# A change to a kernel

A Trainium2 kernel in raw Bass. Each change is traced through the code before it is run; then its result is given, and at the end why.

## The inputs

The reference program's inputs, by name, type and shape:

~~~text
x: float32 [8, 56, 128]
ctx_1024: float32 [8, 1500, 128]
L0_xattn_sa_ln_g: float32 [128]
L0_xattn_sa_ln_b: float32 [128]
L0_xattn_sa_in_w: float32 [384, 128]
L0_xattn_sa_in_b: float32 [384]
L0_xattn_sa_out_w: float32 [128, 128]
L0_xattn_sa_out_b: float32 [128]
L0_xattn_ca_q_ln_g: float32 [128]
L0_xattn_ca_q_ln_b: float32 [128]
L0_xattn_ca_kv_ln_g: float32 [128]
L0_xattn_ca_kv_ln_b: float32 [128]
L0_xattn_ca_in_w: float32 [384, 128]
L0_xattn_ca_in_b: float32 [384]
L0_xattn_ca_out_w: float32 [128, 128]
L0_xattn_ca_out_b: float32 [128]
L0_xattn_moe_ln_g: float32 [128]
L0_xattn_moe_ln_b: float32 [128]
L0_xattn_router_w: float32 [8, 128]
L0_xattn_router_b: float32 [8]
L0_xattn_e_fc1_w: float32 [8, 512, 128]
L0_xattn_e_fc1_b: float32 [8, 512]
L0_xattn_e_fc2_w: float32 [8, 128, 512]
L0_xattn_e_fc2_b: float32 [8, 128]
L1_xattn_Wq: float32 [128, 128]
L1_xattn_bq: float32 [128]
L1_xattn_Wk: float32 [128, 128]
L1_xattn_bk: float32 [128]
L1_xattn_Wv: float32 [128, 128]
L1_xattn_bv: float32 [128]
L1_xattn_Wo: float32 [128, 128]
L1_xattn_bo: float32 [128]
L1_xattn_ln_gamma: float32 [128]
L1_xattn_ln_beta: float32 [128]
~~~

## The kernel

This version passes the check below. Parts that the changes do not touch are left out, as marked.

~~~python
from contextlib import ExitStack
import numpy as np
import concourse.bass as bass
from concourse import mybir
ALU = mybir.AluOpType
ACT = mybir.ActivationFunctionType
AX = mybir.AxisListType
F32 = mybir.dt.float32
BF16 = mybir.dt.bfloat16
B, L, D, T = 8, 56, 128, 1500
H, DH = 16, 8
E, DFF = 8, 512
EPS = 1e-5
N = B * L
TT, TP = 4, 112
PAIRS = H // 2
PR = 2 * DH
K_PART = (0, 0, 0, 1, 1, 2)
Q_PART = (0, 1, 2, 0, 1, 0)
TERMS = len(K_PART)
SROWS = TERMS * PR
MROWS = 2
KROWS = SROWS + MROWS
PC = 2 * L
KC = 125
NCH = T // KC
STEPS = NCH
HSTEP = STEPS // 2
TPAD = KC * (NCH - 1) + 128
THIRD = T // 3
CPT = NCH // 3
VW = 9
VCOLS = 160
SCALE = float(DH) ** -0.5
TILES = PAIRS * 3
CPE = DFF // D
WB = 3
N_LN = 5
RB0, TRI0 = 3 * D, 3 * D + E
K_STEP, BACK_STEP, V_STEP, FORTH_STEP, CTX_STEP = 0, 3, 4, 7, STEPS - 3
Q2_STEP, Q1_STEP = 1, 10
START_TILES = 18
def spread_tiles(own, per):
    tiles = [(0, j) for j in range(TILES - own, TILES)] + [(1, j) for j in range(TILES)]
    assert sum(per) == len(tiles)
    return [tiles[sum(per[:k]):sum(per[:k + 1])] for k in range(STEPS)]
STEP_TILES = spread_tiles(0, (3, 3, 3, 2, 2, 2, 2, 2, 1, 1, 2, 1))
OWN_MX_STEP, NEXT_MX_STEP = 1, 6
FIRST_TILES = spread_tiles(TILES - START_TILES, (3, 3, 3, 3, 2, 2, 2, 3, 2, 2, 2, 3))
FIRST_OWN_MX_STEP, FIRST_NEXT_MX_STEP = 3, 8
SA_STEPS = B + 4
SA_PIECES = {1: (("t", 0, 0), ("t", 0, 1)), 2: (("t", 0, 2), ("k", 0, 0)), 3: (("k", 0, 1), ("k", 0, 2)),
             5: (("t", 1, 0),), 6: (("t", 1, 1),), 7: (("t", 1, 2),)}
class Unit:
    def __init__(self, s, it, c):
        self.s, self.it, self.c = s, it, c
        self.par = c % 2
        self.u = c if it is None else it * 2 + c
    def __add__(self, d):
        return Unit(self.s, self.it, self.c + d)
    def exists(self):
        return self.it is not None or 0 <= self.c < B
    def first(self):
        return self.it is None and self.c == 0
    def tiles(self, k):
        if not (self + 1).exists():
            return []
        return FIRST_TILES[k] if self.first() else STEP_TILES[k]
    def mx_steps(self):
        return (FIRST_OWN_MX_STEP, FIRST_NEXT_MX_STEP) if self.first() else (OWN_MX_STEP, NEXT_MX_STEP)
    def count(self, per, off):
        base = (B * self.s + self.c) * per + off
        return base if self.it is None else self.it * (2 * per) + base
    def pass_par_count(self, per, off):
        base = self.c // 2 * per + off
        return base if self.it is None else self.it * per + base
    def par_count(self, per, off):
        base = (B // 2 * self.s + self.c // 2) * per + off
        return base if self.it is None else self.it * per + base
def wait(eng, sem, value):
    if not isinstance(value, int) or value > 0:
        eng.wait_ge(sem, value)
def run_windows(eng, s, window):
    window(Unit(s, None, 0))
    with eng.Fori(0, 2) as it:
        window(Unit(s, it, 1))
        window(Unit(s, it, 2))
    for u in range(5, B):
        window(Unit(s, None, u))
def build_kernel(nc, x_in, ctx_in, ctxT_in, watt_in, vec_in, rows_in, rwT_in, w1T_in, w2T_in, b2_in,
                 ident_in, mask_in, out):
    with ExitStack() as ctx:
        def sb(name, shape, dt=F32):
            return ctx.enter_context(nc.sbuf_tensor(name, shape, dt))
        def sem(name):
            return ctx.enter_context(nc.semaphore(name))
        ST = ctx.enter_context(nc.psum_tensor("ST", [128, 2, 2, 512], F32))
        SM = ctx.enter_context(nc.psum_tensor("SM", [128, 2, 512], F32))
        PO = ctx.enter_context(nc.psum_tensor("PO", [128, 512], F32))
        MI = ctx.enter_context(nc.psum_tensor("MI", [128, 512], F32))
        MX = [ST[0:MROWS * 4, k % 2, 0, 4 * PC:4 * PC + L].bitcast(BF16) for k in (NEXT_MX_STEP, OWN_MX_STEP)]
        OT = ST[:, FORTH_STEP % 2, 1, 4 * PC:4 * PC + L]
# ... lines 103 to 108 left out
        b2 = sb("b2", [E, 128])
        xt = sb("xt", [TP, TT, D])
        xn = sb("xn", [TP, TT, D])
        hT = sb("hT", [128, N])
        xstat = sb("xstat", [TP, TT, 6])
        xmv = sb("xmv", [TP, TT, 2])
        xvar = sb("xvar", [TP, TT])
        xrstd = sb("xrstd", [TP, TT])
        half_neg = sb("half_neg", [128, 16])
        ones_rows = sb("ones_rows", [MROWS, TPAD], BF16)
        ones_row = sb("ones_row", [1, TP])
        qf = sb("qf", [128, N])
        qr = sb("qr", [128, N])
        qsplit = sb("qsplit", [128, 3, N], BF16)
        qall = sb("qall", [SROWS, PAIRS, N], BF16)
        qst = [sb(f"qst{i}", [KROWS, PAIRS, PC], BF16) for i in range(2)]
        kf = sb("kf", [128, T])
        kr = sb("kr", [128, T])
        ksplit = [sb(f"ksplit{i}", [128, 3, T], BF16) for i in range(2)]
# ... lines 128 to 135 left out
        PT = sb("PT", [128, 2, 2, 4 * PC])
# ... lines 137 to 154 left out
        thr = sb("thr", [128, 2, 4])
        lg = sb("lg", [TP, TT, E])
        cmp = qbd[0:TP].rearrange("p s h q -> p (s h q)")[:, 0:2 * TT * E * E].rearrange(
            "p (s t e f) -> p s t e f", s=2, t=TT, e=E)
        rank = sb("rank", [TP, TT, E])
        top = sb("top", [TP, 3, TT])
        gates = sb("gates", [TP, TT, E])
        gT = sb("gT", [E, N])
        moe = sb("moe", [128, 4 * DFF + CPE * N])
        w1s = [moe[:, DFF * i:DFF * (i + 1)] for i in range(2)]
        w2s = [moe[:, DFF * (2 + i):DFF * (3 + i)].rearrange("f (c d) -> f c d", d=D) for i in range(2)]
        h1 = moe[:, 4 * DFF:].rearrange("f (c n) -> f c n", c=CPE)
        K_BANKS = (MI, ST[:, 0, 0], ST[:, 0, 1])
        def tile_bank(j, banks):
            if j % banks < banks - 2:
                return ST[0:PC, 1, j % banks, 0:THIRD]
            return SM[0:PC, j % 2, 0:THIRD]
        def bias_q(layer):
            return vec[:, WB * layer:WB * layer + 1]
        def bias_k(layer):
            return vec[:, WB * layer + 1:WB * layer + 2]
        def bias_v(layer):
            return vec[:, WB * layer + 2:WB * layer + 3]
        def ln_vec(n, which):
            at = 3 * WB + 2 * n + which
            return vec[:, at:at + 1]
        LN_SA, LN_CAQ, LN_CAKV, LN_MOE, LN_L1 = range(N_LN)
        X_LN = (LN_SA, LN_CAQ, LN_MOE, LN_L1)
# ... lines 183 to 203 left out
        wabs_ready, gam_full, gam_ready, thr_ready, tern1, tern2, tern3, wq_ready = (
            sem("wabs_ready"), sem("gam_full"), sem("gam_ready"), sem("thr_ready"), sem("tern1"), sem("tern2"),
            sem("tern3"), sem("wq_ready"))
# ... lines 207 to 219 left out
        rt_full, lg_ready, cmp_ready, rank_ready, top_ready, gexp_in, gexp_done, gate_step, gates_ready = (
            sem("rt_full"), sem("lg_ready"), sem("cmp_ready"), sem("rank_ready"), sem("top_ready"),
            sem("gexp_in"), sem("gexp_done"), sem("gate_step"), sem("gates_ready"))
        gt_full, gT_ready, b2_full, b2_added = sem("gt_full"), sem("gT_ready"), sem("b2_full"), sem("b2_added")
        fc1_full, gelu_done, fc2_step, expert_added = (
            sem("fc1_full"), sem("gelu_done"), sem("fc2_step"), sem("expert_added"))
# ... lines 226 to 228 left out
        def _(sp):
# ... lines 230 to 233 left out
            def load_ctx(n):
                if n.it is not None or n.c >= 2:
                    sp.wait_ge(xt_full, (n + -2).count(3, 3))
                src = ctx_in[bass.ds(n.u, 1)].rearrange("a (p c) d -> (a p) c d", c=NCH)
                sp.dma_start(cx[n.par][:], src).then_inc(ld_ctx[n.par], 16)
            def load_xT(n):
                sp.wait_ge(vp_full, (n + -2).count(3, 3))
                src = ctxT_in[bass.ds(n.u, 1)].rearrange("a d t -> (a d) t")
                sp.dma_start(xT[n.par][:], src).then_inc(ld_xT[n.par], 16)
# ... lines 243 to 248 left out
            def load_expert(e, j):
                sp.dma_start(w1s[j], w1T_in[bass.ds(e, 1)].rearrange("a i f -> (a i) f")).then_inc(ld_exp[j], 16)
                sp.dma_start(w2s[j], w2T_in[bass.ds(e, 1)].rearrange("a f c d -> (a f) c d")).then_inc(ld_exp[j], 16)
            def load_qall(n):
                sp.wait_ge(qsplit_ready, n + 1)
                for t in range(TERMS):
                    sp.dma_start(qall[t * PR:(t + 1) * PR], qsplit[:, Q_PART[t], :]).then_inc(qall_loaded, 16)
            sp.wait_ge(padded, 1)
            for stack in kst:
                width = stack.shape[2]
                sp.dma_start(stack[SROWS:KROWS], ones_rows[:, 0:width].unsqueeze(1).broadcast_to(
                    [MROWS, PAIRS, width])).then_inc(ld_ones, 16)
            def restack(n, half):
                split = n.count(3, 3) if n.it is None else sp.to_reg(n.count(3, 3))
                if n.s or n.it is not None or n.c >= 2:
                    sp.wait_ge(st_full, (n + -2).count(STEPS, HSTEP * (half + 1)))
                sp.wait_ge(k3_done, split)
                for t in range(TERMS):
                    sp.dma_start(kst[n.par][t * PR:(t + 1) * PR, 4 * half:4 * half + 4, 0:T],
                                 ksplit[n.par][64 * half:64 * half + 64, K_PART[t], :]
                                 ).then_inc(kst_loaded[half][n.par], 16)
            def shift(n, half):
                sp.wait_ge(mx_evac, n.count(2, half + 1))
                sp.dma_start(qst[n.par][SROWS:KROWS, 4 * half:4 * half + 4, :], mrow[:, half, :]
                             ).then_inc(shift_loaded[half][n.par], 16)
            def window(n):
                if n.s == 0 and (n + 3).exists():
                    load_ctx(n + 3)
                if (n + 1).exists():
                    restack(n + 1, 1)
                shift(n, 1)
                if (n + 2).exists():
                    restack(n + 2, 0)
                if (n + 1).exists():
                    shift(n + 1, 0)
                if n.s == 1 and (n + 3).exists():
                    load_xT(n + 3)
            u0, u1 = Unit(0, None, 0), Unit(0, None, 1)
            load_ctx(Unit(0, None, 2))
            restack(u0, 0)
            restack(u0, 1)
            load_expert(0, 0)
            load_expert(1, 1)
            load_qall(0)
            restack(u1, 0)
            shift(u0, 0)
            run_windows(sp, 0, window)
            v0 = Unit(1, None, 0)
            load_xT(v0)
            load_xT(v0 + 1)
            restack(v0, 0)
            restack(v0, 1)
            sp.wait_ge(fc2_step, CPE)
            load_expert(2, 0)
            sp.wait_ge(fc2_step, 2 * CPE)
            load_expert(3, 1)
            with sp.Fori(1, 3) as it:
                for j in range(2):
                    sp.wait_ge(fc2_step, it * (2 * CPE) + (j + 1) * CPE)
                    load_expert(it * 2 + (j + 2), j)
            load_qall(1)
            load_xT(v0 + 2)
            restack(v0 + 1, 0)
            shift(v0, 0)
            run_windows(sp, 1, window)
            sp.wait_ge(x_added, 3)
            sp.dma_start(out.rearrange("(t p) d -> p t d", p=TP), xt[:]).then_inc(stored, 16)
            sp.wait_ge(stored, 16)
        @block.gpsimd
        def _(pool):
            nc.gpsimd.memset(half_neg[:], -0.5)
            nc.gpsimd.memset(mean_w[:], 1.0 / (D * D))
            nc.gpsimd.memset(ones_rows[:], 1.0)
            nc.gpsimd.memset(ones_row[:], 1.0)
            for s in range(2):
                last = nc.gpsimd.memset(kst[s][0:SROWS, :, T:TPAD], 0.0)
            last.then_inc(padded, 1)
            def spread_q(b):
                pool.wait_ge(sa_q, 1)
                wait(pool, sa_sm_full, b - 1)
                nc.gpsimd.tensor_tensor(
                    qbd[:, b % 2], q_sa[:, L * b:L * (b + 1)].unsqueeze(1).broadcast_to([128, H, L]),
                    mask[:, 0:H].unsqueeze(2).broadcast_to([128, H, L]), ALU.mult).then_inc(sa_qbd, 1)
            def token_rstd(n):
                pool.wait_ge(xvar_ready, n + 1)
                nc.gpsimd.tensor_tensor(xrstd[:], xvar[:], half_neg[0:TP, 0:TT], ALU.pow).then_inc(xrstd_ready, 1)
            def ctx_rstd(n):
                pool.wait_ge(cvar_ready, n.count(1, 1))
                nc.gpsimd.tensor_tensor(crstd[:], cvar[:], half_neg[0:KC, 0:NCH], ALU.pow).then_inc(crstd_ready, 1)
            def k_rest(n, i):
                wait(pool, k3_done, n.count(3, i - 2))
                pool.wait_ge(k_evac, n.count(6, 2 * i + 2))
                c = slice(THIRD * i, THIRD * (i + 1))
                nc.gpsimd.tensor_tensor(kr[:, c], kf[:, c], ksplit[n.par][:, 0, c], ALU.subtract).then_inc(kr_done, 1)
            def k_third_part(n, i):
                pool.wait_ge(k2_done, n.count(3, i + 1))
                c = slice(THIRD * i, THIRD * (i + 1))
                nc.gpsimd.tensor_tensor(ksplit[n.par][:, 2, c], kr[:, c], ksplit[n.par][:, 1, c],
                                        ALU.subtract).then_inc(k3_done, 1)
            def k_parts(n, ln_unit):
                k_rest(n, 0)
                k_rest(n, 1)
                k_third_part(n, 0)
                k_rest(n, 2)
                k_third_part(n, 1)
                k_third_part(n, 2)
                if ln_unit is not None:
                    ctx_rstd(ln_unit)
            def window(n):
                ln_unit = n + 3 if n.s == 0 and (n + 3).exists() else None
                if (n + 2).exists():
                    k_parts(n + 2, ln_unit)
            pool.wait_ge(padded, 1)
            token_rstd(0)
            u0, u1 = Unit(0, None, 0), Unit(0, None, 1)
            pool.wait_ge(ld_mask, 16)
            spread_q(0)
            spread_q(1)
            for i in range(SA_STEPS):
# ... lines 368 to 375 left out
                for kind, unit, third in SA_PIECES.get(i - 1, ()):
                    if kind == "k":
                        k_rest(u0, third)
                for kind, unit, third in SA_PIECES.get(i - 3, ()):
                    if kind == "k":
                        k_third_part(u0, third)
            token_rstd(1)
            k_parts(u1, None)
            run_windows(pool, 0, window)
            token_rstd(2)
            v0 = Unit(1, None, 0)
            k_parts(v0, None)
            token_rstd(3)
            k_parts(v0 + 1, None)
            run_windows(pool, 1, window)
        @block.scalar
        def _(act):
            def evac_sa_v():
                for i in range(2):
                    act.wait_ge(sa_vp_full, i + 1)
                    if i == 0:
                        act.wait_ge(v_ones, 1)
                    dst = vaug_sa[:, 4 * i:4 * i + 4, 0:H * VW].rearrange("k b (h c) -> k b h c", c=VW)[:, :, :, 0:DH]
                    nc.scalar.activation(dst, ST[0:L, 0, i].rearrange("k (b h c) -> k b h c", b=4, c=DH),
                                         ACT.Copy).then_inc(sa_v_evac, 1)
            def evac_xT(n, thirds=range(3)):
                for i in thirds:
                    act.wait_ge(xt_full, n.count(3, i + 1))
                    if i == 0 and (n.it is not None or n.c >= 2):
                        act.wait_ge(vp_full, (n + -2).count(3, 3))
                    nc.scalar.activation(xT[n.par][:, THIRD * i:THIRD * (i + 1)], MI[:, 0:THIRD], ACT.Identity,
                                         bias=ln_vec(LN_CAKV, 1), scale=ln_vec(LN_CAKV, 0)).then_inc(xt_evac, 1)
            def evac_k(n, i, bank=MI):
                act.wait_ge(kp_full, n.count(3, i + 1))
                if i == 0:
                    for half in range(2):
                        wait(act, kst_loaded[half][n.par], n.par_count(16 * TERMS, 0))
                wait(act, kr_done, n.count(3, i - 2))
                c = slice(THIRD * i, THIRD * (i + 1))
                nc.scalar.activation(kf[:, c], bank[:, 0:THIRD], ACT.Identity, bias=bias_k(n.s + 1)).then_inc(k_evac, 1)
                nc.scalar.activation(ksplit[n.par][:, 0, c], bank[:, 0:THIRD], ACT.Identity,
                                     bias=bias_k(n.s + 1)).then_inc(k_evac, 1)
            def evac_v(n, i):
                act.wait_ge(vp_full, n.count(3, i + 1))
                if i == 0:
                    if n.s == 0 and n.it is None and n.c < 2:
                        act.wait_ge(v_ones, 1)
                    else:
                        act.wait_ge(pv_done, (n + -2).count(STEPS, STEPS))
                dst = vaug[n.par][:, CPT * i:CPT * (i + 1), 0:H * VW].rearrange(
                    "k b (h c) -> k b h c", c=VW)[:, :, :, 0:DH]
                nc.scalar.activation(dst, MI[0:KC, :].rearrange("k (b h c) -> k b h c", b=CPT, c=DH),
                                     ACT.Copy).then_inc(v_evac, 1)
            def evac_mx(n, half):
                act.wait_ge(mx_full, n.count(2, half + 1))
                prev = n + -1
                if n.s or n.it is not None or n.c >= 1:
                    act.wait_ge(shift_loaded[half][prev.par], prev.par_count(16, 16))
                nc.scalar.activation(mrow[:, half, :], MX[half], ACT.Copy
                                     ).then_inc(mx_evac, 1)
            def exp_step(n, k):
                act.wait_ge(st_full, n.count(STEPS, k + 1))
                wait(act, pv_done, n.count(STEPS, k - 1))
                nc.scalar.activation(PT[:, k % 2], ST[:, k % 2, :, 0:4 * PC], ACT.Exp, scale=SCALE
                                     ).then_inc(exp_done, 1)
            def evac_po(n):
                act.wait_ge(pv_done, n.count(STEPS, STEPS))
                nc.scalar.activation(po[:], PO[:, 0:2 * PC], ACT.Copy).then_inc(po_evac, 1)
            def evac_on(n):
                act.wait_ge(ld_vec, 16)
                act.wait_ge(ont_full, n.count(1, 1))
                nc.scalar.activation(attnT[:, bass.ds(n.u * L, L)], OT, ACT.Identity,
                                     bias=bias_v(n.s + 1)).then_inc(ont_evac, 1)
# ... lines 449 to 466 left out
            def start_pass(s):
                first = Unit(s, None, 0)
                for i in range(3):
                    evac_v(first, i)
                if s == 0:
                    evac_xT(first + 2, (0, 1))
                evac_mx(first, 0)
                if s == 0:
                    evac_xT(first + 2, (2,))
            def finish_pass(s):
                last = Unit(s, None, B - 1)
                evac_po(last)
                evac_on(last)
# ... lines 480 to 486 left out
            def evac_piece(kind, unit, third):
                n = Unit(0, None, unit)
                if kind == "t":
                    evac_xT(n, (third,))
                else:
                    evac_k(n, third)
            for i in range(SA_STEPS):
# ... lines 494 to 501 left out
                if 0 <= i - 1 < B:
                    b = i - 1
                    act.wait_ge(sa_tp_full, b + 1)
                    wait(act, sa_pv, b - 1)
                    nc.scalar.activation(PT[0:L, b % 2], ST[0:L, b % 2, :, 0:4 * PC], ACT.Copy).then_inc(sa_pt, 1)
                if i < B:
                    act.wait_ge(sa_sub, i + 1)
                    nc.scalar.activation(p_sa[:, i % 2], p_sa[:, i % 2], ACT.Exp, scale=SCALE).then_inc(sa_exp, 1)
                if 0 <= i - 2 < B:
                    b = i - 2
# ... lines 512 to 515 left out
                    evac_piece(*pieces[1])
            for i in range(3):
                evac_k(u1, i, K_BANKS[i])
            start_pass(0)
            run_windows(act, 0, window)
            finish_pass(0)
            v0 = Unit(1, None, 0)
            for i in range(3):
                evac_k(v0, i, K_BANKS[i])
            act.wait_ge(gexp_in, 1)
            nc.scalar.activation(gates[:], lg[:], ACT.Exp).then_inc(gexp_done, 1)
            def gelus(it):
                for i in range(2 * CPE):
                    act.wait_ge(ld_vec, 16)
                    act.wait_ge(fc1_full, it * (2 * CPE) + (i + 1))
                    if not isinstance(it, int) or i >= CPE:
                        act.wait_ge(fc2_step, it * (2 * CPE) + (i + 1 - CPE))
                    c = i % CPE
                    nc.scalar.activation(h1[:, c], ST[:, c // 2, c % 2, 0:N], ACT.Gelu,
                                         bias=vec[:, bass.ds(it * (2 * CPE) + (B1_AT + i), 1)]).then_inc(gelu_done, 1)
            gelus(0)
            with act.Fori(1, E // 2) as it:
# ... lines 538 to 544 left out
        def _(dve):
            def token_ln(n):
                if n == 0:
                    dve.wait_ge(ld_x, 32)
                elif n == 3:
                    dve.wait_ge(expert_added, E)
                else:
                    dve.wait_ge(x_added, n)
                for t in range(TT):
                    last = nc.vector.bn_stats(xstat[:, t], xt[:, t])
                last.then_inc(xstat_ready, 1)
                dve.wait_ge(xstat_ready, n + 1)
                for t in range(TT):
                    last = nc.vector.bn_aggr(xmv[:, t], xstat[:, t])
                last.then_inc(xmv_ready, 1)
                dve.wait_ge(xmv_ready, n + 1)
                nc.vector.tensor_scalar(xvar[:], xmv[:, :, 1], EPS, None, ALU.add).then_inc(xvar_ready, 1)
                dve.wait_ge(xrstd_ready, n + 1)
                for t in range(TT):
                    last = nc.vector.tensor_scalar(xn[:, t], xt[:, t], xmv[:, t, 0:1], xrstd[:, t:t + 1],
                                                   ALU.subtract, ALU.mult)
                last.then_inc(xn_ready, 1)
            def token_gain(n):
                dve.wait_ge(lnt_full, n + 1)
                if n == 0:
                    dve.wait_ge(ld_vec, 16)
                nc.vector.tensor_scalar(hT[:], SM[:, 0, 0:N], ln_vec(X_LN[n], 0), ln_vec(X_LN[n], 1),
                                        ALU.mult, ALU.add).then_inc(hT_ready, 1)
# ... lines 573 to 585 left out
            def ctx_stats(n, chunks):
                if chunks[0] == 0:
                    dve.wait_ge(ld_ctx[n.par], n.par_count(16, 16))
                for c in chunks:
                    last = nc.vector.bn_stats(cstat[:, c], cx[n.par][:, c])
                if chunks[-1] == NCH - 1:
                    last.then_inc(cstat_ready, 1)
            def ctx_aggregate(n):
                for c in range(NCH):
                    last = nc.vector.bn_aggr(cmv[:, c], cstat[:, c])
                last.then_inc(cmv_ready, 1)
                dve.wait_ge(cmv_ready, n.count(1, 1))
                nc.vector.tensor_scalar(cvar[:], cmv[:, :, 1], EPS, None, ALU.add).then_inc(cvar_ready, 1)
            def ctx_normalise(n, thirds=range(3)):
                dve.wait_ge(crstd_ready, n.count(1, 1))
                for i in thirds:
                    for c in range(CPT * i, CPT * (i + 1)):
                        last = nc.vector.tensor_scalar(cx[n.par][:, c], cx[n.par][:, c], cmv[:, c, 0:1],
                                                       crstd[:, c:c + 1], ALU.subtract, ALU.mult)
                    last.then_inc(cn_ready, 1)
            def k_second_part(n, i):
                dve.wait_ge(kr_done, n.count(3, i + 1))
                c = slice(THIRD * i, THIRD * (i + 1))
                nc.vector.tensor_copy(ksplit[n.par][:, 1, c], kr[:, c]).then_inc(k2_done, 1)
            def reduce_tile(n, j, banks=2):
                dve.wait_ge(sm_full, n.count(TILES, j + 1))
                nc.vector.tensor_reduce(mxp[:, j // 3, j % 3:j % 3 + 1], tile_bank(j, banks), AX.X,
                                        ALU.max).then_inc(sm_red, 1)
            def max_parts(n, half):
                dve.wait_ge(sm_red, n.count(TILES, TILES // 2 * (half + 1)))
                nc.vector.tensor_reduce(nmx[:], mxp[:, 4 * half:4 * half + 4], AX.X, ALU.max, negate=True
                                        ).then_inc(nmx_ready, 1)
                wait(dve, mx_full, n.count(2, half))
                dve.wait_ge(nmx_ready, n.count(2, half + 1))
                nc.vector.tensor_copy(mparts[:, 0], nmx[:]).then_inc(m1_ready, 1)
                dve.wait_ge(m1_ready, n.count(2, half + 1))
                nc.vector.tensor_tensor(mparts[:, 1], nmx[:], mparts[:, 0], ALU.subtract).then_inc(mparts_ready, 1)
            def place_q(n, half):
                if n.it is None and n.c == 0 and half == 0:
                    dve.wait_ge(qall_loaded, 16 * TERMS * (n.s + 1))
                if n.s or n.it is not None or n.c >= 2:
                    dve.wait_ge(st_full, (n + -2).count(STEPS, HSTEP * (half + 1)))
                pairs = slice(4 * half, 4 * half + 4)
                for hh in range(2):
                    last = nc.vector.tensor_scalar(
                        qst[n.par][0:SROWS, pairs, L * hh:L * (hh + 1)], qall[:, pairs, bass.ds(n.u * L, L)],
                        mask[0:SROWS, H + hh:H + hh + 1], None, ALU.mult)
                last.then_inc(qst_ready, 1)
            def normalise(bank, full, rden_sem, done, full_at, rden_at, par):
                dve.wait_ge(full, full_at)
                heads = bank[0:L].rearrange("q (h x) -> q h x", x=32)
                nc.vector.reciprocal(rden[:], heads[:, :, DH]).then_inc(rden_sem, 1)
                dve.wait_ge(rden_sem, rden_at)
                nc.vector.tensor_tensor(on[:, par], heads[:, :, 0:DH],
                                        rden[:].unsqueeze(2).broadcast_to([L, H, DH]), ALU.mult).then_inc(done, 1)
            def normalise_unit(n):
                normalise(MI, pot_full, rden_ready, norm_done, n.count(1, 1), n.count(1, 1), n.par)
            def add_projection(n):
                dve.wait_ge(op_full, n + 1)
                nc.vector.tensor_tensor(xt[:], xt[:], PO[0:TP, :].rearrange("p (t d) -> p t d", t=TT), ALU.add
                                        ).then_inc(x_added, 1)
            def window(n):
# ... lines 648 to 651 left out
                for k in range(STEPS):
                    tiles = n.tiles(k)
                    if tiles:
                        if k == 5 and ln_unit is not None:
                            dve.wait_ge(cstat_ready, ln_unit.count(1, 1))
                        reduce_tile(n + tiles[0][0], tiles[0][1])
                        if k == 0 and not n.first():
# ... lines 659 to 691 left out
            dve.wait_ge(sa_qp_full, 1)
            nc.vector.tensor_scalar(q_sa[:], MI[:, 0:N], bias_q(0), None, ALU.add).then_inc(sa_q, 1)
            dve.wait_ge(cstat_ready, u0.count(1, 1))
            ctx_aggregate(u0)
            nc.vector.tensor_reduce(wabs[:], watt[:, 2], AX.X, ALU.add, apply_absolute_value=True
                                    ).then_inc(wabs_ready, 1)
            for i in range(SA_STEPS):
# ... lines 699 to 713 left out
                if i == 0:
                    dve.wait_ge(gam_full, 1)
                    nc.vector.tensor_copy(gam[:], MI[:, 0:4]).then_inc(gam_ready, 1)
                    ctx_normalise(u0, (0, 1))
                if i == 1:
                    ctx_normalise(u0, (2,))
                    ctx_stats(u1, every)
                if i == 2:
                    dve.wait_ge(cstat_ready, u1.count(1, 1))
                    ctx_aggregate(u1)
                if i == 4:
# ... lines 725 to 729 left out
                if i == 7:
                    dve.wait_ge(cstat_ready, (u0 + 2).count(1, 1))
                    ctx_aggregate(u0 + 2)
                if i in (9, 10, 11):
# ... lines 734 to 753 left out
            dve.wait_ge(tern3, 1)
            nc.vector.tensor_tensor(watt[:, 2], watt[:, 2], wt[:, 1], ALU.add).then_inc(wq_ready, 1)
            def start_pass(s):
                first = Unit(s, None, 0)
                place_q(first, 0)
                place_q(first, 1)
                for j in range(START_TILES):
                    reduce_tile(first, j, banks=4)
                    if j == START_TILES - 2:
                        place_q(first + 1, 0)
                    if j in (1, 4, 7):
                        k_second_part(first + 1, j // 3)
                    if j == TILES // 2 - 1:
                        max_parts(first, 0)
            def finish_pass(s):
                normalise_unit(Unit(s, None, B - 1))
                add_projection(s + 1)
            start_pass(0)
            run_windows(dve, 0, window)
            finish_pass(0)
            v0 = Unit(1, None, 0)
            token_ln(2)
            token_gain(2)
            dve.wait_ge(ld_rows, 48)
            dve.wait_ge(rt_full, 1)
            rb = rows[:, RB0:RB0 + E].unsqueeze(1).broadcast_to([TP, TT, E])
            nc.vector.tensor_tensor(lg[:], SM[0:TP, 1, 0:TT * E].rearrange("p (t e) -> p t e", t=TT), rb, ALU.add
                                    ).then_inc(lg_ready, 1)
            dve.wait_ge(lg_ready, 1)
            mine = lg[:].unsqueeze(3).broadcast_to([TP, TT, E, E])
            other = lg[:].unsqueeze(2).broadcast_to([TP, TT, E, E])
            tri = rows[:, TRI0:TRI0 + E * E].unsqueeze(1).broadcast_to([TP, TT, E * E])
            nc.vector.tensor_tensor(cmp[:, 0], other, mine, ALU.is_gt)
            nc.vector.tensor_tensor(cmp[:, 1], other, mine, ALU.is_equal)
            nc.vector.tensor_reduce(top[:, 0], lg[:], AX.X, ALU.max).then_inc(cmp_ready, 1)
            dve.wait_ge(cmp_ready, 1)
            eq = cmp[:, 1].rearrange("p t e f -> p t (e f)")
# ... lines 791 to 796 left out
            nc.vector.tensor_tensor(lg[:], lg[:], top[:, 0].unsqueeze(2).broadcast_to([TP, TT, E]), ALU.subtract
                                    ).then_inc(gexp_in, 1)
            dve.wait_ge(gexp_in, 1)
            nc.vector.tensor_scalar(rank[:], rank[:], 1.5, None, ALU.is_lt).then_inc(rank_ready, 1)
            dve.wait_ge(gexp_done, 1)
            dve.wait_ge(rank_ready, 1)
            nc.vector.tensor_tensor(gates[:], gates[:], rank[:], ALU.mult).then_inc(gate_step, 1)
            dve.wait_ge(gate_step, 1)
            nc.vector.tensor_reduce(top[:, 1], gates[:], AX.X, ALU.add).then_inc(gate_step, 1)
            dve.wait_ge(gate_step, 2)
            nc.vector.reciprocal(top[:, 2], top[:, 1]).then_inc(gate_step, 1)
            dve.wait_ge(gate_step, 3)
            nc.vector.tensor_tensor(gates[:], gates[:], top[:, 2].unsqueeze(2).broadcast_to([TP, TT, E]), ALU.mult
                                    ).then_inc(gates_ready, 1)
            for i in range(3):
                k_second_part(v0, i)
            def add_experts(it):
                for j in range(2):
                    dve.wait_ge(fc2_step, it * (2 * CPE) + (j + 1) * CPE)
                    wait(dve, expert_added, it * 2 + j)
                    for t in range(TT):
                        last = nc.vector.scalar_tensor_tensor(
                            out=xt[:, t], in0=SM[0:TP, j, D * t:D * (t + 1)], scalar=gates[:, t, bass.ds(it * 2 + j, 1)],
                            in1=xt[:, t], op0=ALU.mult, op1=ALU.add)
                    last.then_inc(expert_added, 1)
            add_experts(0)
            dve.wait_ge(gt_full, 1)
            nc.vector.tensor_copy(gT[:], MI[0:E, 0:N]).then_inc(gT_ready, 1)
            dve.wait_ge(b2_full, 1)
            dve.wait_ge(expert_added, 2)
            nc.vector.tensor_tensor(xt[:], xt[:], MI[0:TP, :].rearrange("p (t d) -> p t d", t=TT), ALU.add
                                    ).then_inc(b2_added, 1)
            dve.wait_ge(b2_added, 1)
            with dve.Fori(1, E // 2) as it:
                add_experts(it)
# ... lines 832 to 838 left out
        def _(pe):
            mm = nc.tensor.matmul
            def misc_free(prev):
                if prev is not None:
                    pe.wait_ge(*prev)
            def transpose_tokens(n):
                pe.wait_ge(xn_ready, n + 1)
                for t in range(TT):
                    last = nc.tensor.transpose(SM[:, 0, TP * t:TP * (t + 1)], xn[:, t], ident[0:TP, 0:TP])
                last.then_inc(lnt_full, 1)
            def project_q(n, ln):
                pe.wait_ge(hT_ready, ln + 1)
                mm(SM[:, 0, 0:N], watt[:, n + 1, 0], hT[:], start=True, stop=True).then_inc(qp_full, 1)
            def project_out(n, done):
                pe.wait_ge(*done)
                for t in range(TT):
                    tile = PO[0:TP, D * t:D * (t + 1)]
                    mm(tile, attnT[:, TP * t:TP * (t + 1)], watt[:, n, 3], start=True, stop=False)
                    last = mm(tile, ones_row[:], rows[0:1, D * n:D * (n + 1)], start=False, stop=True)
                last.then_inc(op_full, 1)
            def transpose_ctx(n, i, prev):
                misc_free(prev)
                pe.wait_ge(cn_ready, n.count(3, i + 1))
                for c in range(CPT):
                    last = nc.tensor.transpose(MI[:, KC * c:KC * (c + 1)], cx[n.par][:, CPT * i + c],
                                               ident[0:KC, 0:KC])
                last.then_inc(xt_full, 1)
                return xt_evac, n.count(3, i + 1)
            def project_k(n, i, prev, bank=MI):
                misc_free(prev)
                if n.s == 0:
                    pe.wait_ge(xt_evac, n.count(3, i + 1))
                else:
                    pe.wait_ge(ld_xT[n.par], n.pass_par_count(16, 16))
                mm(bank[:, 0:THIRD], watt[:, n.s + 1, 1], xT[n.par][:, THIRD * i:THIRD * (i + 1)],
                   start=True, stop=True).then_inc(kp_full, 1)
                return k_evac, n.count(6, 2 * i + 2)
            def project_v(n, i, prev):
                misc_free(prev)
                if i == 0 and n.s == 0:
                    pe.wait_ge(xt_evac, n.count(3, 3))
                for c in range(CPT):
                    at = KC * (CPT * i + c)
                    last = mm(MI[0:KC, D * c:D * (c + 1)], xT[n.par][:, at:at + KC], watt[:, n.s + 1, 2],
                              start=True, stop=True)
                last.then_inc(vp_full, 1)
                return v_evac, n.count(3, i + 1)
            def project_k_apart(n, prev):
                for i in range(3):
                    last = project_k(n, i, prev, K_BANKS[i])
                return last
            def transpose_max(n, half):
                pe.wait_ge(mparts_ready, n.count(2, half + 1))
                nc.tensor.transpose(MX[half], mparts[:].rearrange("q m p -> q (m p)"),
                                    identb[0:PC, 0:PC]).then_inc(mx_full, 1)
            def transpose_po(bank):
                for half in range(2):
                    for hh in range(2):
                        at = 256 * half + (128 - VW) * hh
                        last = mm(bank[0:L, at:at + 128], po[:, PC * half + L * hh:PC * half + L * (hh + 1)],
                                  ident[:], start=True, stop=True, skip_group_check=True)
                return last
            def output_back(n, prev):
                misc_free(prev)
                pe.wait_ge(po_evac, n.count(1, 1))
                transpose_po(MI).then_inc(pot_full, 1)
                return norm_done, n.count(1, 1)
            def output_forth(n):
                pe.wait_ge(norm_done, n.count(1, 1))
                mm(OT, on[:, n.par].rearrange("q h d -> q (h d)"), ident[0:L, 0:L], start=True, stop=True
                   ).then_inc(ont_full, 1)
# ... lines 910 to 927 left out
            def max_tile(n, j, banks=2):
                if j == 0:
                    pe.wait_ge(qst_ready, n.count(2, 1))
                    pe.wait_ge(kst_loaded[0][n.par], n.par_count(16 * TERMS, 16 * TERMS))
                if j == TILES // 2:
                    pe.wait_ge(qst_ready, n.count(2, 2))
                    pe.wait_ge(kst_loaded[1][n.par], n.par_count(16 * TERMS, 16 * TERMS))
                wait(pe, sm_red, n.count(TILES, j + 1 - banks))
                at = THIRD * (j % 3)
                mm(tile_bank(j, banks), qst[n.par][0:SROWS, j // 3], kst[n.par][0:SROWS, j // 3, at:at + THIRD],
                   start=True, stop=True).then_inc(sm_full, 1)
            def values(n, k):
                half = k // HSTEP
                pe.wait_ge(exp_done, n.count(STEPS, k + 1))
                if k == 0:
                    wait(pe, po_evac, n.count(1, 0))
                if k < HSTEP:
                    pe.wait_ge(v_evac, n.count(3, (2 * k + 1) // CPT + 1))
                for cc in range(2):
                    c = 2 * (k % HSTEP) + cc
                    for p in range(4):
                        at = 2 * VW * (4 * half + p)
                        last = mm(PO[32 * p:32 * p + 32, PC * half:PC * (half + 1)], vaug[n.par][:, c, at:at + 32],
                                  PT[0:KC, k % 2, cc, PC * p:PC * (p + 1)], start=(k == 0 and cc == 0),
                                  stop=(k % HSTEP == HSTEP - 1 and cc == 1), skip_group_check=True)
                last.then_inc(pv_done, 1)
# ... lines 954 to 986 left out
            pe.wait_ge(hT_ready, 1)
            mm(MI[:, 0:N], watt[:, 0, 0], hT[:], start=True, stop=True).then_inc(sa_qp_full, 1)
            mm(PO[:, 0:N], watt[:, 0, 1], hT[:], start=True, stop=True).then_inc(sa_kp_full, 1)
            for i in range(2):
# ... lines 991 to 997 left out
            pe.wait_ge(padded, 1)
            mm(MI[:, 0:4], mean_w[:], wabs[:], start=True, stop=True).then_inc(gam_full, 1)
            prev = (gam_ready, 1)
            def piece(kind, unit, third, prev):
                n = Unit(0, None, unit)
                if kind == "t":
                    return transpose_ctx(n, third, prev)
                return project_k(n, third, prev)
# ... lines 1006 to 1051 left out
                if len(pieces) > 1:
                    prev = piece(*pieces[1], prev)
                if 0 <= i - 3 < B:
                    b = i - 3
                    pe.wait_ge(sa_po, b + 1)
                    wait(pe, sa_norm, b)
                    transpose_po(SM[:, 1]).then_inc(sa_pot, 1)
            pe.wait_ge(ld_rows, 48)
            project_out(0, (sa_att, B))
            transpose_tokens(1)
            pe.wait_ge(padded, 1)
            pe.wait_ge(ld_ones, 32)
            project_q(0, 1)
            prev = project_k_apart(u1, prev)
            def start_pass(s, prev):
                first = Unit(s, None, 0)
                for j in range(START_TILES):
                    max_tile(first, j, banks=4)
                    if j in (1, 4, 7):
                        prev = project_v(first, j // 3, prev)
                    if s == 0 and j in (10, 13, 16):
                        prev = transpose_ctx(first + 2, (10, 13, 16).index(j), prev)
                    if j == TILES // 2 + 3:
                        transpose_max(first, 0)
            def finish_pass(s):
                last = Unit(s, None, B - 1)
                values(last, STEPS - 1)
                prev = output_back(last, (v_evac, last.count(3, 3)))
                output_forth(last)
                return prev
            start_pass(0, prev)
            run_windows(pe, 0, window)
            prev = finish_pass(0)
            project_out(1, (ont_evac, B))
            v0 = Unit(1, None, 0)
            pe.wait_ge(wq_ready, 1)
            prev = project_k_apart(v0, prev)
            transpose_tokens(2)
            pe.wait_ge(hT_ready, 3)
            for t in range(TT):
                last = mm(SM[0:TP, 1, E * t:E * (t + 1)], hT[:, TP * t:TP * (t + 1)], rwT[:], start=True, stop=True)
            last.then_inc(rt_full, 1)
            def experts(it):
                def fc1(i):
                    j, c = i // CPE, i % CPE
                    if c == 0:
                        pe.wait_ge(ld_exp[j], it * 32 + 32)
                    if not isinstance(it, int) or i >= CPE:
                        pe.wait_ge(gelu_done, it * (2 * CPE) + (i + 1 - CPE))
                    mm(ST[:, c // 2, c % 2, 0:N], w1s[j][:, D * c:D * (c + 1)], hT[:], start=True, stop=True
                       ).then_inc(fc1_full, 1)
                def fc2(i):
                    j, c = i // CPE, i % CPE
                    pe.wait_ge(gelu_done, it * (2 * CPE) + (i + 1))
                    if i == 0 and isinstance(it, int):
                        pe.wait_ge(lg_ready, 1)
                    if c == 0 and not isinstance(it, int):
                        pe.wait_ge(expert_added, it * 2 + (j - 1))
                    for t in range(TT):
                        last = mm(SM[0:TP, j, D * t:D * (t + 1)], h1[:, c, TP * t:TP * (t + 1)], w2s[j][:, c],
                                  start=(c == 0 and t == 0), stop=(c == CPE - 1), skip_group_check=True)
                    last.then_inc(fc2_step, 1)
                fc1(0)
                for i in range(2 * CPE):
                    if i + 1 < 2 * CPE:
                        fc1(i + 1)
                    fc2(i)
            misc_free(prev)
            experts(0)
            pe.wait_ge(gates_ready, 1)
            for t in range(TT):
                last = nc.tensor.transpose(MI[0:E, TP * t:TP * (t + 1)], gates[:, t], ident[0:TP, 0:TP])
            last.then_inc(gt_full, 1)
            pe.wait_ge(gT_ready, 1)
            for t in range(TT):
                last = mm(MI[0:TP, D * t:D * (t + 1)], gT[:, TP * t:TP * (t + 1)], b2[:], start=True, stop=True)
            last.then_inc(b2_full, 1)
            with pe.Fori(1, E // 2) as it:
                experts(it)
            prev = (b2_added, 1)
            transpose_tokens(3)
            project_q(1, 3)
            prev = project_k_apart(v0 + 1, prev)
            start_pass(1, prev)
            run_windows(pe, 1, window)
            prev = finish_pass(1)
            project_out(2, (ont_evac, 2 * B))
def _orders():
    n = np.arange(D)
    q_order = (n % PAIRS) * PR + n // PAIRS
    k_order = ((n // 64) * 4 + n % 4) * PR + n % 64 // 4
    half, member, pair, dim = n // 64, n // 32 % 2, n // 8 % 4, n % 8
    o_order = (8 * half + 2 * pair + member) * DH + dim
    return q_order, k_order, o_order
def kernel(**inputs):
# ... lines 1147 to 1151 left out
    def attention(wq, wk, wv, wo, k_order):
        return np.stack([wq.T[:, q_order], wk.T[:, k_order], wv.T, wo.T[o_order]])
# ... lines 1154 to 1165 left out
    before = np.tril(np.ones((E, E), np.float32), -1)
# ... lines 1167 to 1184 left out
    for name, array in arrays.items():
        feeds[f"in_{name}"] = np.ascontiguousarray(array)
        args.append(nc.dram_tensor(f"in_{name}", array.shape, F32, kind="ExternalInput").ap())
    args.append(nc.dram_tensor("out_x", (N, D), F32, kind="ExternalOutput").ap())
# ... lines 1189 to 1192 left out
~~~

## The check

Each version is built for the chip and then run in the instruction-level simulator with its race detector on. The run must end, and the outputs must be finite and agree with the reference within bounds. A version can fail by a data race, a semaphore race, a deadlock, NaN or inf, wrong values, a read of memory that it has not written, or a refusal by the build. The simulator fills memory that was never written with NaN and refuses most reads of bytes that still belong to an earlier tile.

## Change 1, to the kernel above

~~~diff
--- before.py
+++ after.py
@@ -46,7 +46,7 @@
     return [tiles[sum(per[:k]):sum(per[:k + 1])] for k in range(STEPS)]
 STEP_TILES = spread_tiles(0, (3, 3, 3, 2, 2, 2, 2, 2, 1, 1, 2, 1))
 OWN_MX_STEP, NEXT_MX_STEP = 1, 6
-FIRST_TILES = spread_tiles(TILES - START_TILES, (3, 3, 3, 3, 2, 2, 2, 3, 2, 2, 2, 3))
+FIRST_TILES = spread_tiles(TILES - START_TILES, (3, 3, 3, 3, 2, 2, 3, 3, 2, 2, 2, 2))
 FIRST_OWN_MX_STEP, FIRST_NEXT_MX_STEP = 3, 8
 SA_STEPS = B + 4
 SA_PIECES = {1: (("t", 0, 0), ("t", 0, 1)), 2: (("t", 0, 2), ("k", 0, 0)), 3: (("k", 0, 1), ("k", 0, 2)),
@@ -115,6 +115,7 @@
         xvar = sb("xvar", [TP, TT])
         xrstd = sb("xrstd", [TP, TT])
         half_neg = sb("half_neg", [128, 16])
+        euler = sb("euler", [TP, TT, E])
         ones_rows = sb("ones_rows", [MROWS, TPAD], BF16)
         ones_row = sb("ones_row", [1, TP])
         qf = sb("qf", [128, N])
@@ -164,7 +165,7 @@
         w1s = [moe[:, DFF * i:DFF * (i + 1)] for i in range(2)]
         w2s = [moe[:, DFF * (2 + i):DFF * (3 + i)].rearrange("f (c d) -> f c d", d=D) for i in range(2)]
         h1 = moe[:, 4 * DFF:].rearrange("f (c n) -> f c n", c=CPE)
-        K_BANKS = (MI, ST[:, 0, 0], ST[:, 0, 1])
+        K_BANKS = (ST[:, 0, 0], ST[:, 0, 1], MI)
         def tile_bank(j, banks):
             if j % banks < banks - 2:
                 return ST[0:PC, 1, j % banks, 0:THIRD]
@@ -290,26 +291,26 @@
             load_expert(0, 0)
             load_expert(1, 1)
             load_qall(0)
+            shift(u0, 0)
             restack(u1, 0)
-            shift(u0, 0)
             run_windows(sp, 0, window)
             v0 = Unit(1, None, 0)
             load_xT(v0)
             load_xT(v0 + 1)
-            restack(v0, 0)
-            restack(v0, 1)
             sp.wait_ge(fc2_step, CPE)
             load_expert(2, 0)
             sp.wait_ge(fc2_step, 2 * CPE)
             load_expert(3, 1)
+            restack(v0, 0)
+            restack(v0, 1)
             with sp.Fori(1, 3) as it:
                 for j in range(2):
                     sp.wait_ge(fc2_step, it * (2 * CPE) + (j + 1) * CPE)
                     load_expert(it * 2 + (j + 2), j)
             load_qall(1)
             load_xT(v0 + 2)
+            shift(v0, 0)
             restack(v0 + 1, 0)
-            shift(v0, 0)
             run_windows(sp, 1, window)
             sp.wait_ge(x_added, 3)
             sp.dma_start(out.rearrange("(t p) d -> p t d", p=TP), xt[:]).then_inc(stored, 16)
@@ -317,6 +318,7 @@
         @block.gpsimd
         def _(pool):
             nc.gpsimd.memset(half_neg[:], -0.5)
+            nc.gpsimd.memset(euler[:], float(np.e))
             nc.gpsimd.memset(mean_w[:], 1.0 / (D * D))
             nc.gpsimd.memset(ones_rows[:], 1.0)
             nc.gpsimd.memset(ones_row[:], 1.0)
@@ -345,9 +347,14 @@
                 c = slice(THIRD * i, THIRD * (i + 1))
                 nc.gpsimd.tensor_tensor(ksplit[n.par][:, 2, c], kr[:, c], ksplit[n.par][:, 1, c],
                                         ALU.subtract).then_inc(k3_done, 1)
-            def k_parts(n, ln_unit):
+            def gates_exp():
+                pool.wait_ge(gexp_in, 1)
+                nc.gpsimd.tensor_tensor(gates[:], euler[:], lg[:], ALU.pow).then_inc(gexp_done, 1)
+            def k_parts(n, ln_unit, between=None):
                 k_rest(n, 0)
                 k_rest(n, 1)
+                if between is not None:
+                    between()
                 k_third_part(n, 0)
                 k_rest(n, 2)
                 k_third_part(n, 1)
@@ -384,7 +391,7 @@
             run_windows(pool, 0, window)
             token_rstd(2)
             v0 = Unit(1, None, 0)
-            k_parts(v0, None)
+            k_parts(v0, None, gates_exp)
             token_rstd(3)
             k_parts(v0 + 1, None)
             run_windows(pool, 1, window)
@@ -522,8 +529,6 @@
             v0 = Unit(1, None, 0)
             for i in range(3):
                 evac_k(v0, i, K_BANKS[i])
-            act.wait_ge(gexp_in, 1)
-            nc.scalar.activation(gates[:], lg[:], ACT.Exp).then_inc(gexp_done, 1)
             def gelus(it):
                 for i in range(2 * CPE):
                     act.wait_ge(ld_vec, 16)
@@ -774,6 +779,7 @@
             v0 = Unit(1, None, 0)
             token_ln(2)
             token_gain(2)
+            k_second_part(v0, 0)
             dve.wait_ge(ld_rows, 48)
             dve.wait_ge(rt_full, 1)
             rb = rows[:, RB0:RB0 + E].unsqueeze(1).broadcast_to([TP, TT, E])
@@ -808,8 +814,8 @@
             dve.wait_ge(gate_step, 3)
             nc.vector.tensor_tensor(gates[:], gates[:], top[:, 2].unsqueeze(2).broadcast_to([TP, TT, E]), ALU.mult
                                     ).then_inc(gates_ready, 1)
-            for i in range(3):
-                k_second_part(v0, i)
+            k_second_part(v0, 1)
+            k_second_part(v0, 2)
             def add_experts(it):
                 for j in range(2):
                     dve.wait_ge(fc2_step, it * (2 * CPE) + (j + 1) * CPE)
@@ -819,6 +825,7 @@
                             out=xt[:, t], in0=SM[0:TP, j, D * t:D * (t + 1)], scalar=gates[:, t, bass.ds(it * 2 + j, 1)],
                             in1=xt[:, t], op0=ALU.mult, op1=ALU.add)
                     last.then_inc(expert_added, 1)
+            dve.wait_ge(gates_ready, 1)
             add_experts(0)
             dve.wait_ge(gt_full, 1)
             nc.vector.tensor_copy(gT[:], MI[0:E, 0:N]).then_inc(gT_ready, 1)
@@ -1058,11 +1065,11 @@
                     transpose_po(SM[:, 1]).then_inc(sa_pot, 1)
             pe.wait_ge(ld_rows, 48)
             project_out(0, (sa_att, B))
+            prev = project_k_apart(u1, prev)
             transpose_tokens(1)
             pe.wait_ge(padded, 1)
             pe.wait_ge(ld_ones, 32)
             project_q(0, 1)
-            prev = project_k_apart(u1, prev)
             def start_pass(s, prev):
                 first = Unit(s, None, 0)
                 for j in range(START_TILES):
@@ -1075,23 +1082,30 @@
                         transpose_max(first, 0)
             def finish_pass(s):
                 last = Unit(s, None, B - 1)
+                k_unit = Unit(1, None, 0) if s == 0 else None
                 values(last, STEPS - 1)
+                if k_unit:
+                    pe.wait_ge(wq_ready, 1)
+                    project_k(k_unit, 0, None, K_BANKS[0])
                 prev = output_back(last, (v_evac, last.count(3, 3)))
+                if k_unit:
+                    project_k(k_unit, 1, None, K_BANKS[1])
                 output_forth(last)
+                if k_unit:
+                    prev = project_k(k_unit, 2, prev, K_BANKS[2])
                 return prev
             start_pass(0, prev)
             run_windows(pe, 0, window)
             prev = finish_pass(0)
             project_out(1, (ont_evac, B))
             v0 = Unit(1, None, 0)
-            pe.wait_ge(wq_ready, 1)
-            prev = project_k_apart(v0, prev)
             transpose_tokens(2)
             pe.wait_ge(hT_ready, 3)
             for t in range(TT):
                 last = mm(SM[0:TP, 1, E * t:E * (t + 1)], hT[:, TP * t:TP * (t + 1)], rwT[:], start=True, stop=True)
             last.then_inc(rt_full, 1)
             def experts(it):
+                ahead = CPE - 1 if isinstance(it, int) else 1
                 def fc1(i):
                     j, c = i // CPE, i % CPE
                     if c == 0:
@@ -1111,10 +1125,11 @@
                         last = mm(SM[0:TP, j, D * t:D * (t + 1)], h1[:, c, TP * t:TP * (t + 1)], w2s[j][:, c],
                                   start=(c == 0 and t == 0), stop=(c == CPE - 1), skip_group_check=True)
                     last.then_inc(fc2_step, 1)
-                fc1(0)
+                for i in range(ahead):
+                    fc1(i)
                 for i in range(2 * CPE):
-                    if i + 1 < 2 * CPE:
-                        fc1(i + 1)
+                    if i + ahead < 2 * CPE:
+                        fc1(i + ahead)
                     fc2(i)
             misc_free(prev)
             experts(0)
@@ -1129,9 +1144,9 @@
             with pe.Fori(1, E // 2) as it:
                 experts(it)
             prev = (b2_added, 1)
+            prev = project_k_apart(v0 + 1, prev)
             transpose_tokens(3)
             project_q(1, 3)
-            prev = project_k_apart(v0 + 1, prev)
             start_pass(1, prev)
             run_windows(pe, 1, window)
             prev = finish_pass(1)
~~~

### Trace

1. Hunks in order.
- `FIRST_TILES`: steps 6 and 11 change from 2/3 tiles to 3/2. This touches SM banks, `sm_full` and `sm_red`.
- New `euler` [112, 4, 8] fp32, 128 bytes per partition.
- `K_BANKS` becomes (ST00, ST01, MI).
- SP: `shift(u0, 0)` goes before `restack(u1, 0)`, and `shift(v0, 0)` before `restack(v0 + 1, 0)`. `restack(v0, *)` goes after `load_expert(3, 1)`.
- Pool: memset of `euler`, and `gates_exp` inside `k_parts(v0)`. The ACT Exp is removed.
- DVE: `k_second_part(v0, 0)` is earlier, with a new `wait_ge(gates_ready, 1)`.
- PE: `project_k_apart(u1)` and `(v0 + 1)` are earlier. v0's K moves into `finish_pass(0)`. `ahead` is 3 for `it=0`.

2. Tiles. The new tuple sums to 12+2+2+3+3+2+2+2+2 = 30, and the list has 6+24 = 30. Cumulative counts were 12,14,16,18,21 at steps 3..7 and are now 12,14,16,19,22. The next unit's tile 12 (index 18) moves from step 7 to step 6. `max_tile` there needs `qst_ready` count(2,2) and `kst_loaded[1]`. The load is the first restack of SP's window and depends only on `k3_done`. Is `place_q(n+1, 1)` issued on DVE before that reduce? The lines of the DVE window are left out. In ordinary windows tile 12 already falls in step 4 (3,6,9,11,13). The next unit's half 0 needs 18 tiles by step 8, and 19 are done at step 6. No printed line breaks; this stays a small residue.

3. K banks for u1. PE now writes ST00 and ST01 right after `project_out(0, (sa_att, B))`. Earlier tenants are the self-attention blocks, for example ACT's copy `ST[0:L, b % 2, :, 0:4 * PC]`. `sa_att >= 8` means every block's output is finished, and that output depends on those copies. MI waits on `prev`, last set by piece ("t",1,2) to `(xt_evac, 6)`, and each K third waits `xt_evac` 4, 5, 6. PE meets no wait on K evacuation until `project_v` at j=1, with `k_evac >= 12`. All three banks are then free before `transpose_max` at j=15 writes MX[0] in ST00. Start tiles with four banks use ST10, ST11, SM0 and SM1, so they are disjoint. ACT uses the same tuple for evacuation, so it closes.

4. `finish_pass(0)`. Unit 7's step 10 scores are in ST[:,0] and step 11's in ST[:,1]. `values(last, 11)` waits for exp_done of step 11. ACT is strict FIFO per the Trainium skill's TensorE page, so step 10's read is over before K writes ST00 with `prev` None. The same holds for ST01. OT lies in ST11, another bank. K third 2 goes to MI with `prev = (norm_done, 8)`, after DVE's read of MI. Its operands: `wq_ready` is waited, and `project_k` waits `ld_xT[0] >= 16`. SP issues that load after its pass-0 windows, with `vp_full` 21 (unit 6's V, the last reader of xT[0]). SP's last window needs only unit 7's own max, which precedes PE's finish, so there is no cycle.

5. The returned `prev` is (k_evac, 8*6+6 = 54). ACT reaches `evac_k(v0)` after `evac_po` and `evac_on`, both fed before PE's last K. `kst_loaded` waits ask for 4*96 = 384 per half, from unit 6's restack. `misc_free(prev)` before `experts(0)` waits for 54, so fc1 may overwrite ST00 and ST01.

6. Pool gates. Order: `token_rstd(2)`, `k_rest(0)`, `k_rest(1)`, wait gexp_in, pow, `k_third_part(0)`. DVE order: `token_ln(2)`, gain, `k_second_part(v0, 0)` (kr_done 25), logits, gexp_in, rank, wait gexp_done. Does either wait on something behind it? Pool's k_evac 50 and 52 come from ACT, which needs kr_done 22 and 23, already past. DVE's kr_done 25 comes from Pool before its gexp_in wait. Later, kr_done 27 needs `k_rest(2)`, which needs k3_done 24 and k_evac 54. There is no cycle.

7. Pool operands. `euler`, `lg` and `gates` are all SBUF fp32 with the same shape, and pow on Pool is already used for rstd. `euler` is written by Pool before its later `padded` wait. It is read over the same partitions, each core on its own 16, so the GPSIMD warning about another core's partitions does not apply. `lg` is complete at gexp_in and not rewritten. exp is reproduced as e to a non-positive power, with 1 at the maximum; rounding e to fp32 gives only a tiny relative error. DVE multiplies `gates` after `gexp_done`.

8. DVE's read of `gates` as a pointer scalar in `add_experts(0)` now has only two copies before it. The Trainium skill's VectorE page warns that DRAIN does not order such a read. The added `dve.wait_ge(gates_ready, 1)` orders it. Removing the ACT Exp drops one ACT wait on gexp_in; `gelus(0)` has its own waits on fc1_full and ld_vec.

9. Experts, `ahead = 3`. Prologue: fc1(0..2). At i=0: fc1(3), fc2(0). At i=1: fc1(4) waits `ld_exp[1]` 32 and gelu_done 1, then reuses ST00 after gelu 0. At i=4: fc1(7) waits gelu_done 4 and reuses ST11. At i=5..7 only fc2 runs. Gelu 4 waits fc2_step 1, issued before fc1(4), so h1 slot 0 is free. Can gelu 7 stall? It needs fc2_step 4, and fc2(3) precedes fc1(7). The first fc1(3) uses ST11, whose OT was read, since `project_out(1)` waits ont_evac 8. fc2(0) still waits lg_ready before bank SM1 is reused. In the loop `ahead` is 1, as before.

10. SP moves. `restack(v0)` now follows fc2_step 8. Experts 0 and 1 need neither kst nor k3 of v0, and their weights were loaded early. k3_done 27 follows DVE's two copies before `add_experts`. Trip it=1 uses experts 2 and 3, already issued. Consumers of kst[0] start in `start_pass(1)`. `shift(v0, 0)` no longer follows `restack(v0 + 1, 0)`. Does it overwrite qst[0] rows still being read? It waits mx_evac of v0. That follows `place_q(v0)`, which waits st_full of unit 6, and the transposes come after it on PE. It closes. `shift(u0, 0)` needs mx_evac 1, which needs only u0's keys. ACT's earlier `evac_k(u1)` has no kst wait (value 0), so no loop forms through the delayed `restack(u1, 0)`.

11. `project_k_apart(v0 + 1)` runs before token transpose 3. Each `fc2` waited for its gelu, so all ST reads are over, and `b2_added` frees MI. `ld_xT[1] >= 16` comes from SP before the experts. PE then proceeds to the transposes without waiting on ACT, whatever the left-out ACT lines order.

12. Space grows by 128 bytes per partition; the total cannot be formed from the printed lines. No fault was found. The riskiest new access is v0's K written into ST00 inside `finish_pass` with no bank wait of its own. It is closed by `pe.wait_ge(exp_done, n.count(STEPS, k + 1))` in `values(last, STEPS - 1)`. The residue is tile 12 at step 6 against the left-out window. The forecast is that the check passes.

Verdict before the run: it passes the check (chance of passing: 86 in 100).

### Result

The version passed the check.

## Why change 1 passed

A near version failed with a data race:

~~~text
RaceCondition: Single-core race (core 0)
READ(gates) without proper synchronization with prior op WRITE(gates) which is DVE instruction #725, but this READ is only synchronized with DVE instructions through #724.
Prior Instruction I-3236 : DVE TensorTensor wait:S[gate_step]>=3 out=[dt.float32@gates_set:[[32, 112], [1, 32]]] in=[dt.float32@gates_set:[[32, 112], [1, 32]], dt.float32@top_set+8:[[12, 112], [1, 4], [0, 8]]] op=AluOpType.mult  update:S[gates_ready]++1
[cut]
~~~

From that version to this one:

~~~diff
--- before.py
+++ after.py
@@ -826,4 +826,5 @@
                             in1=xt[:, t], op0=ALU.mult, op1=ALU.add)
                     last.then_inc(expert_added, 1)
+            dve.wait_ge(gates_ready, 1)
             add_experts(0)
             dve.wait_ge(gt_full, 1)
~~~

The weak point is DVE's read of `gates[:, t, ...]` as a pointer scalar in `add_experts(0)`, after DVE's own final multiply.

In the passing kernel no wait named `gates_ready` on DVE. A detour ordered the pair. `k_second_part(v0, 0)` was issued after the multiply and raised `k2_done` to 25. Pool's `k_third_part` waited for 25 before `k_rest(n, 2)`. DVE's last copy waited for that rest, `kr_done` 27.

The change moves the first copy above the gate chain, so `k2_done` 25 no longer covers the multiply. The two copies left behind it send nothing back that DVE awaits before the read. `fc2_step` 4 does not help either, because PE waits for `gates_ready` only after `experts(0)`.

`dve.wait_ge(gates_ready, 1)` orders the pair directly. The near version lacks just that line. Its message names the write, the multiply that updates `gates_ready`, and says the read is synchronized only through #724, likely the reciprocal behind `gate_step` 3.

The rule comes from the message: program order on DVE does not cover a read of its own earlier write. The Trainium skill's VectorE page agrees that DRAIN is no fence, yet reports that one intervening DVE op removed the stale read. Two copies intervene here, so harm on a chip looks unlikely (not run).

The trace in hindsight. The forecast was right. Step 8 decided it: it named the pointer-scalar read and the added wait. It did not say that the old order rested on `k2_done` 25 feeding `kr_done` 27.
Step 2 is false in "depends only on `k3_done`": SP's first window runs `load_ctx` first in pass 0, behind `xt_full` 6, and in pass 1 `restack(n + 1, 1)` also waits for `st_full` 96, which pass 0 has already reached.
Step 10 is false in "needs only u0's keys": before `max_parts(first, 0)` DVE issues three `k_second_part(first + 1, j // 3)` copies, which need u1's keys, and ACT reaches `evac_mx(first, 0)` only after `evac_k(u1)`, `evac_v` and two thirds of `evac_xT(first + 2, (0, 1))`. None of the printed waits there needs `restack(u1, 0)`, so its conclusion of no loop stands.
Step 2's residue about tile 12, and step 12's repeat of it, rested on the left-out DVE window; the simulator pass settles it for the checker only.

To carry over. When a DVE instruction that signals another engine is moved above a DVE write, check whether a later DVE read of that write relied on the signal's round trip, and look for a wait on the write's own semaphore.
